# Two attention layers, each followed by an expert feed-forward with residuals

A Trainium2 kernel in raw Bass, and a series of changes to it. Each change is traced through the code, then its result is given.

The activations stay in SBUF as `X`, 16 tiles of 128 rows handled as four chunks of four tiles, and each engine runs its own program inside `nc.Block()`. For each layer the front projects Q, K and V, splits Q and K into three bf16 parts, stores them in DRAM, and SP loads them per head into the two slots each of `QS` and `KS`. Attention takes row maxima from scores in `PS` banks 0 to 3, exponentiates shifted scores in banks 4 and 5, and accumulates weighted values in banks 6 and 7. The last feed-forward scales the activations per expert with weights from `CWB` and runs 32 gate, up and down matmuls per chunk. All order across engines comes from semaphores, and `Chain` keeps the counts of `link_sem`, `var_ready` and `std_ready` across `Fori` loops.

## The inputs

The reference program's inputs, by name, type and shape:

~~~text
L0_attn_x: float32 [1, 2048, 128]
L0_attn_w_qkv: float32 [384, 128]
L0_attn_w_proj: float32 [128, 128]
L0_attn_b_proj: float32 [128]
L0_ffn_gate_w: float32 [8, 128]
L0_ffn_expert_w: float32 [8, 128, 128]
L1_attn_Wq: float32 [128, 128]
L1_attn_bq: float32 [128]
L1_attn_Wk: float32 [128, 128]
L1_attn_bk: float32 [128]
L1_attn_Wv: float32 [128, 128]
L1_attn_bv: float32 [128]
L1_attn_Wo: float32 [128, 128]
L1_attn_bo: float32 [128]
L1_ffn_w_router: float32 [128, 8]
L1_ffn_w_gating: float32 [128, 8]
L1_ffn_w_gate: float32 [8, 128, 512]
L1_ffn_w_up: float32 [8, 128, 512]
L1_ffn_w_down: float32 [8, 512, 128]
~~~

## The kernel

This version passes the check below. Parts that the changes do not touch are left out, as marked.

~~~python
import concourse.bass as bass
from concourse import mybir
from contextlib import ExitStack
FP32 = mybir.dt.float32
BF16 = mybir.dt.bfloat16
ALU = mybir.AluOpType
ACT = mybir.ActivationFunctionType
AX = mybir.AxisListType
P = 128
N = 2048
NT = N // P
C = 512
NC = N // C
TC = C // P
H = 16
HD = P // H
SCALE = HD ** -0.5
NE = 8
F = 512
FB = F // P
LN_EPS = 1e-5
MASKED = -9e15
GATE_TEMP = 0.1
PARTS = 3
ROWS = PARTS * PARTS * HD
NAT_ROWS = 96
SHIFT_ROW = 96
T_ROWS = SHIFT_ROW + PARTS
class Chain:
    def __init__(self, sem):
        self.sem, self.n, self.turn, self.per, self.start = sem, 0, None, 0, 0
    def enter(self, turn, per):
        self.turn, self.per, self.start = turn, per, self.n
    def leave(self, turns):
        assert self.n - self.start == self.per, (self.n - self.start, self.per)
        self.n, self.turn = self.start + self.per * turns, None
    def value(self):
        return self.n if self.turn is None else self.turn * self.per + self.n
def sandwich(nc, x_in, w_qkv, w_proj, b_proj, gate_w, expert_w, Wq, bq, Wk, bk, Wv, bv, Wo, bo,
             w_router, w_gating, w_gate, w_up, w_down, out):
    ctx = ExitStack()
    with ctx:
        def sb(name, shape, dt=FP32):
            return ctx.enter_context(nc.sbuf_tensor(name, shape, dt))
        sems = {}
        def sem(name):
            if name not in sems:
                sems[name] = ctx.enter_context(nc.semaphore(name))
            return sems[name]
        X = sb("X", [P, NT, P])
        XN = sb("XN", [P, NT, P])
        XT = sb("XT", [P, N])
        ON = sb("ON", [P, NT, P])
# ... lines 54 to 57 left out
        WT = sb("WT", [P, 16, P])
# ... lines 59 to 91 left out
        A = sb("A", [P, 20480])
        V = A[:, 0:2048].rearrange("p (t h d) -> p t h d", t=NT, h=H)
        VH = [A[:, 2048 + 512 * s:2560 + 512 * s].rearrange("p (t d) -> p t d", t=NT)
              for s in range(2)]
        QS = [A[:, 8192 + 1024 * s:8192 + 1024 * (s + 1)].bitcast(BF16) for s in range(2)]
        KS = [A[:, 10240 + 1024 * s:10240 + 1024 * (s + 1)].bitcast(BF16) for s in range(2)]
        QP = A[:, 12288:15360].bitcast(BF16).rearrange("p (a n) -> p a n", a=PARTS)
        KP = A[:, 15360:18432].bitcast(BF16).rearrange("p (a n) -> p a n", a=PARTS)
        QF = [A[:, 18432 + C * i:18432 + C * (i + 1)] for i in range(2)]
        QR = [A[:, 19456 + C * i:19456 + C * (i + 1)] for i in range(2)]
# ... lines 102 to 104 left out
        CWB = [A[:, 4096 * i:4096 * (i + 1)].rearrange("p (e n) -> p e n", e=NE) for i in range(2)]
        HB = [A[:, 8192 + C * i:8192 + C * (i + 1)] for i in range(4)]
        SG = [A[:, 10240 + C * i:10240 + C * (i + 1)] for i in range(4)]
        XC = [A[:, 12288 + C * i:12288 + C * (i + 1)] for i in range(2)]
        Wd = A[:, 16384:20480].rearrange("p (k h) -> p k h", h=P)
        W_Q, W_K, W_V, W_O = (0, 4), (1, 5), (2, 6), (3, 7)
        W_E = 8
        PS = ctx.enter_context(nc.psum_tensor("PS", [P, 8 * C], FP32))
        def bank(i, n=1):
            return PS[:, i * C:(i + n) * C]
        QD = [nc.dram_tensor(f"q_parts{l}", (PARTS, P, N), BF16, kind="Internal").ap() for l in range(2)]
        KD = [nc.dram_tensor(f"k_parts{l}", (PARTS, P, N), BF16, kind="Internal").ap() for l in range(2)]
        CD = nc.dram_tensor("cw_rows", (NE, N), FP32, kind="Internal").ap()
        link_sem = sem("dve_link")
        link_chain = Chain(link_sem)
        var_chain, std_chain = Chain(sem("var_ready")), Chain(sem("std_ready"))
        act_norms = [Chain(sem("var_ready")), Chain(sem("std_ready"))]
        def dve_link(dve, ins):
            link_chain.n += 1
            ins.then_inc(link_chain.sem, 1)
            dve.wait_ge(link_chain.sem, link_chain.value())
        def hold_wait():
            nc.vector.tensor_copy(held[:, 1:2], held[:, 0:1])
        def dve_norm(dve, src, ready=None):
            hold_wait()
            for t in range(TC):
                ins = nc.vector.bn_stats(stats[:, t, :], src(t))
            dve_link(dve, ins)
            hold_wait()
            for t in range(TC):
                ins = nc.vector.bn_aggr(mv[:, t, :], stats[:, t, :])
            dve_link(dve, ins)
            var_chain.n += 1
            nc.vector.tensor_scalar(var_eps[:, :], mv[:, :, 1], LN_EPS, None, ALU.add).then_inc(var_chain.sem, 1)
            std_chain.n += 1
            dve.wait_ge(std_chain.sem, std_chain.value())
            dve_link(dve, nc.vector.reciprocal(rstd[:, :], std[:, :]))
        def dve_scale(dst, src, t):
            return nc.vector.tensor_scalar(dst, src, mv[:, t, 0:1], rstd[:, t:t + 1],
                                           ALU.subtract, ALU.mult)
        def act_std(act):
            v, s = act_norms
            v.n += 1
            s.n += 1
            act.wait_ge(v.sem, v.value())
            nc.scalar.activation(std[:, :], var_eps[:, :], ACT.Sqrt).then_inc(s.sem, 1)
        def tile_of(buf, c, t):
            return buf[:, c * TC + t, :]
        def chunk_of(buf, c):
            return buf[:, bass.ds(c * TC, TC), :]
        def cols(c, t=0, n=C):
            return bass.ds(c * C + t * P, n)
        def loop(eng, chains, per, turns=NC):
            class L:
                def __enter__(s):
                    s.f = eng.Fori(0, turns)
                    i = s.f.__enter__()
                    for ch, p in zip(chains, per):
                        ch.enter(i, p)
                    return i
                def __exit__(s, *a):
                    for ch in chains:
                        if a[0] is None:
                            ch.leave(turns)
                    return s.f.__exit__(*a)
            return L()
        def key_tiles(l, c):
            return NT if l == 0 else TC * (c + 1)
        ORDER = [[0, 1, 2, 3], [0, 3, 1, 2]]
        LEAD = 2
        def max_items(l, c):
            items = []
            for t in range(TC):
                n = N if l == 0 else (TC * c + t + 1) * P
                for s, k0 in enumerate(range(0, n, 2 * C)):
                    pieces = []
                    for k in range(k0, min(k0 + 2 * C, n), C):
                        w = min(C, n - k)
                        pieces.append((k, w, l == 1 and k + w == n))
                    items.append((t, s, pieces))
            return items
        SLOTS = [[2, 2, 2, 2], [1, 1, 2, 2]]
        STEPS = [sum(key_tiles(l, c) for c in range(NC)) for l in range(2)]
        ITEMS = [sum(len(max_items(l, c)) for c in range(NC)) for l in range(2)]
        def units(l, pair_first, pair_last):
            order, res, step = ORDER[l], [], 0
            item0 = [0]
            for j in range(2 * NC + LEAD):
                item0.append(item0[-1] + len(max_items(l, order[j % NC])))
            for j in range(2 * NC):
                c = order[j % NC]
                v = j + LEAD
                ahead = None if pair_last and v >= 2 * NC else (v // NC, order[v % NC], item0[v])
                res.append((j, j // NC, c, step, ahead))
                step += key_tiles(l, c)
            return res
        def o_pos(l, c, nitems):
            at = 3
            return at, sum(1 for k in range(nitems) if k * key_tiles(l, c) // max(nitems, 1) < at)
        def m_pos(l, c):
            return 8 if key_tiles(l, c) > 8 else key_tiles(l, c)
        class Turn:
            def __init__(self, l, g):
                self.l, self.g = l, g
            def steps(self, n):
                return self.g * (2 * STEPS[self.l]) + n
            def items(self, n):
                return self.g * (2 * ITEMS[self.l]) + n
            def units(self, n):
                return self.g * (2 * NC) + n
            def heads(self, n):
                return self.g * 2 + n
        def pairs(eng, l, body):
            body(Turn(l, 0), True, False)
            with eng.Fori(1, H // 2 - 1) as g:
                body(Turn(l, g), False, False)
            body(Turn(l, H // 2 - 1), False, True)
        def asem(l, name):
            return sem(f"{name}{l}")
        def pe_max_item(pe, l, T, s, c, r, item):
            t, _, pieces = item
            if not (isinstance(T.g, int) and T.g == 0 and r < 2):
                pe.wait_ge(asem(l, "max_taken"), T.items(r - 1))
            at = (r % 2) * 2
            q = QS[s % 2][0:NAT_ROWS, c * C + t * P:c * C + (t + 1) * P]
            for n, (k, w, diag) in enumerate(pieces):
                dst = PS[:, (at + n) * C:(at + n) * C + w]
                ins = nc.tensor.matmul(dst, q, KS[s % 2][0:NAT_ROWS, k:k + w], start=True, stop=not diag)
                if diag:
                    ins = nc.tensor.matmul(dst[:, w - P:w], identb[:, :], mask_nat[:, :], start=False, stop=True)
            ins.then_inc(asem(l, "max_scores"), 1)
        def pe_max_transpose(pe, l, T, v):
            pe.wait_ge(asem(l, "max_parts_ready"), T.units(v + 1))
            dst = PS[0:PARTS * TC, (6 + v % 2) * C:(6 + v % 2) * C + P // 2].bitcast(BF16)
            nc.tensor.transpose(dst, max_parts[:, v % 2, :, :].rearrange("p a t -> p (a t)"),
                                identb[:, :]).then_inc(asem(l, "max_rows"), 1)
        def pe_attention(pe, l):
            pe.wait_ge(sem(f"v_taken{l}"), NC)
            pe.wait_ge(asem(l, "operands"), OPERANDS)
            T0 = Turn(l, 0)
            r = 0
            for v in range(LEAD):
                for item in max_items(l, ORDER[l][v]):
                    pe_max_item(pe, l, T0, 0, ORDER[l][v], r, item)
                    r += 1
                if v == 0:
                    pe_max_transpose(pe, l, T0, 0)
            def body(T, first, last):
                for j, s, c, step0, ahead in units(l, first, last):
                    nk = key_tiles(l, c)
                    items = max_items(l, ahead[1]) if ahead else []
                    opos, _ = o_pos(l, c, len(items))
                    mpos = m_pos(l, c)
                    has_o = not (first and j == 0)
                    has_m = not (last and j == 2 * NC - 1)
                    ob = (6 + j % 2) * C
                    r = 0
                    def scores(i):
                        n = step0 + i
                        if not (first and n < 2):
                            pe.wait_ge(asem(l, "exp_done"), T.steps(n - 1))
                        if i == 0:
                            pe.wait_ge(asem(l, "max_shift"), T.units(j + 1) * 48)
                        q0 = P * (i - (nk - TC)) if l == 1 and i >= nk - TC else 0
                        dst = PS[:, (4 + n % 2) * C + q0:(5 + n % 2) * C]
                        diag = l == 1 and i >= nk - TC
                        ins = nc.tensor.matmul(dst, KS[s][0:T_ROWS, i * P:(i + 1) * P],
                                               QS[s][0:T_ROWS, c * C + q0:(c + 1) * C], start=True, stop=not diag)
# ... lines 273 to 275 left out
                    def weigh(i):
                        n = step0 + i
                        pe.wait_ge(asem(l, "exp_done"), T.steps(n + 1))
                        if i == 0 and not (first and j < 2):
                            pe.wait_ge(asem(l, "o_used"), T.units(j - 1))
                        diag = l == 1 and i >= nk - TC
                        q0 = P * (i % TC) if diag and c > 0 else 0
                        src = probs_diag[:, i % TC, q0:C] if diag else probs[:, n % 4, :]
                        g = i % TC
                        nc.tensor.matmul(PS[32 * g:32 * g + 32, ob + q0:ob + C], VH[s][:, i, :], src,
                                         start=i < TC, stop=i >= nk - TC,
                                         skip_group_check=True).then_inc(asem(l, "weighed"), 1)
# ... lines 288 to 291 left out
                    for i in range(nk + 2):
                        if i == opos and has_o:
                            pe.wait_ge(asem(l, "o_copied"), T.units(j))
                            for t in range(TC):
                                ins = nc.tensor.transpose(
# ... lines 297 to 299 left out
                        if i == mpos and has_m:
                            if has_o:
                                pe.wait_ge(asem(l, "o_used"), T.units(j))
                            pe_max_transpose(pe, l, T, j + 1)
                        if i < nk:
# ... lines 305 to 316 left out
        def act_o_copy(act, l, T, j):
            n = sum(key_tiles(l, ORDER[l][u % NC]) for u in range(j + 1)) if j >= 0 else 0
            act.wait_ge(asem(l, "weighed"), T.steps(n))
            if not (isinstance(T.g, int) and T.g == 0 and j < 2):
                act.wait_ge(asem(l, "o_used"), T.units(j - 1))
            nc.scalar.copy(o_sb[:, j % 2, :], bank(6 + j % 2)).then_inc(asem(l, "o_copied"), 1)
        def act_max_copy(act, l, T, v):
            act.wait_ge(asem(l, "max_rows"), T.units(v + 1))
            if not (isinstance(T.g, int) and T.g == 0 and v < 2):
                act.wait_ge(asem(l, "max_shift"), T.units(v - 1) * 48)
            src = PS[0:PARTS * TC, (6 + v % 2) * C:(6 + v % 2) * C + P // 2].bitcast(BF16)
            nc.scalar.copy(max_row[0:PARTS * TC, v % 2, :], src).then_inc(asem(l, "max_row_copied"), 1)
        def act_attention(act, l):
            act_max_copy(act, l, Turn(l, 0), 0)
            def body(T, first, last):
                for j, s, c, step0, ahead in units(l, first, last):
                    nk = key_tiles(l, c)
                    for i in range(nk):
# ... lines 335 to 348 left out
                        nc.scalar.activation(dst, PS[:, (4 + n % 2) * C + q0:(5 + n % 2) * C], ACT.Exp,
                                             scale=SCALE).then_inc(asem(l, "exp_done"), 1)
                    if nk == m_pos(l, c) and not (last and j == 2 * NC - 1):
                        act_max_copy(act, l, T, j + 1)
            pairs(act, l, body)
            act_o_copy(act, l, Turn(l, H // 2 - 1), 2 * NC - 1)
        def dve_max_chain(dve, l, T, v):
            c = ORDER[l][v % NC]
            dve_link(dve, nc.vector.tensor_reduce(neg_max[:, :], mx[:, v % 2, :, 0:SLOTS[l][c]], AX.X, ALU.max,
                                                  negate=True))
            if not (isinstance(T.g, int) and T.g == 0 and v < 2):
                dve.wait_ge(asem(l, "max_rows"), T.units(v - 1))
            m = max_parts[:, v % 2]
            dve_link(dve, nc.vector.tensor_copy(m[:, 0, :], neg_max[:, :]))
            dve_link(dve, nc.vector.tensor_tensor(rest1[:, :], neg_max[:, :], m[:, 0, :], ALU.subtract))
            dve_link(dve, nc.vector.tensor_copy(m[:, 1, :], rest1[:, :]))
            nc.vector.tensor_tensor(m[:, 2, :], rest1[:, :], m[:, 1, :], ALU.subtract)\
                .then_inc(asem(l, "max_parts_ready"), 1)
        MAX_LINKS = 4
        def dve_reduce(dve, l, T, v, r, item):
            t, slot, pieces = item
            w = pieces[-1][0] + pieces[-1][1] - pieces[0][0]
            dve.wait_ge(asem(l, "max_scores"), T.items(r + 1))
            at = (r % 2) * 2 * C
            return nc.vector.tensor_reduce(mx[:, v % 2, t, slot:slot + 1], PS[:, at:at + w], AX.X, ALU.max)\
                .then_inc(asem(l, "max_taken"), 1)
        def dve_output(dve, l, T, j, s, c):
            dve.wait_ge(asem(l, "o_transposed"), T.units(j + 1))
            if not (isinstance(T.g, int) and T.g == 0 and j == 0):
                dve.wait_ge(asem(l, "o_used"), T.units(j))
            src = bank(6 + j % 2).rearrange("p (t g d) -> p t d g", t=TC, g=4)
            dve_link(dve, nc.vector.tensor_reduce(osum[:, :, :], src[:, :, 0:HD + 1, :], AX.X, ALU.add))
            dve_link(dve, nc.vector.reciprocal(oinv[:, :], osum[:, :, HD]))
            dst = ON[:, c * TC:(c + 1) * TC, bass.ds(T.heads(s) * HD, HD)]
            nc.vector.tensor_tensor(dst, osum[:, :, 0:HD], oinv[:, :].unsqueeze(2).broadcast_to((P, TC, HD)),
                                    ALU.mult).then_inc(asem(l, "o_used"), 1)
        OUT_LINKS = 2
        def dve_attention(dve, l):
            T0 = Turn(l, 0)
            r = 0
            for v in range(LEAD):
                for item in max_items(l, ORDER[l][v]):
# ... lines 391 to 394 left out
            def body(T, first, last):
                for j, s, c, step0, ahead in units(l, first, last):
                    items = max_items(l, ahead[1]) if ahead else []
                    _, before = o_pos(l, c, len(items))
                    pj = j - 1
                    for n in range(len(items) + 1):
                        if n == before and not (first and j == 0):
                            dve_output(dve, l, T, pj, pj // NC if pj >= 0 else -1, ORDER[l][pj % NC])
                        if n < len(items):
                            dve_reduce(dve, l, T, j + LEAD, ahead[2] + n, items[n])
# ... lines 405 to 418 left out
            dve_output(dve, l, Turn(l, H // 2 - 1), 2 * NC - 1, 1, ORDER[l][NC - 1])
        def pool_attention(pool, l):
            pool.wait_ge(sem(f"v_taken{l}"), NC)
            def values(T, s, free):
                if free:
                    pool.wait_ge(asem(l, "weighed"), T.steps((s - 1) * STEPS[l]))
                nc.gpsimd.tensor_copy(VH[s % 2][:, :, 0:HD], V[:, :, T.heads(s), :]).then_inc(asem(l, "values"), 1)
            def body(T, first, last):
                for s in range(2):
                    values(T, s, not first)
            pairs(pool, l, body)
        OPERANDS = 2 * PARTS * 16
        def sp_operands(sp, l, head, s):
            for a in range(PARTS):
                rows = slice(a * PARTS * HD, (a + 1) * PARTS * HD)
                q = bass.AP(QD[l].tensor, head * (HD * N) + a * P * N, [[0, PARTS], [N, HD], [1, N]])
                k = bass.AP(KD[l].tensor, head * (HD * N), [[P * N, PARTS], [N, HD], [1, N]])
                sp.dma_start(QS[s][rows, :], q).then_inc(asem(l, "operands"), 16)
                sp.dma_start(KS[s][rows, :], k).then_inc(asem(l, "operands"), 16)
        def sp_max_rows(sp, l, T, v):
            c, s = ORDER[l][v % NC], (v // NC) % 2
            sp.wait_ge(asem(l, "max_row_copied"), T.units(v + 1))
            for a in range(PARTS):
                dst = QS[s][SHIFT_ROW + a:SHIFT_ROW + a + 1, c * C:(c + 1) * C].rearrange("p (t n) -> p t n", t=TC)
                sp.dma_start(dst, max_row[a * TC:(a + 1) * TC, v % 2, :]).then_inc(asem(l, "max_shift"), 16)
# ... lines 444 to 447 left out
            def body(T, first, last):
                for j, s, c, step0, ahead in units(l, first, last):
                    if j % NC == 0 and not (last and s == 1):
                        if not (first and s == 0):
                            sp.wait_ge(asem(l, "weighed"), T.steps(s * STEPS[l]))
                        sp_operands(sp, l, T.heads(s + 1), (s + 1) % 2)
                    if not (last and j == 2 * NC - 1):
                        sp_max_rows(sp, l, T, j + 1)
            pairs(sp, l, body)
        def dve_front(dve, l):
# ... lines 458 to 462 left out
            with loop(dve, [link_chain], [6]) as c:
# ... lines 464 to 475 left out
                else:
                    b = bias_bc[:, 1, :].rearrange("p (h d) -> p h d", h=H).unsqueeze(1).broadcast_to((P, TC, H, HD))
                    ins = nc.vector.tensor_tensor(dst, src, b, ALU.add)
                ins.then_inc(sem(f"v_taken{l}"), 1)
        def pe_transposes(src, b):
            for t in range(TC):
                ins = nc.tensor.transpose(PS[:, b * C + t * P:b * C + (t + 1) * P], src(t), ident[:, :])
            return ins
        def pe_front(pe, l):
            for c in range(NC):
# ... lines 486 to 489 left out
                for i, w in ((0, W_Q[l]), (1, W_K[l])):
                    pe.wait_ge(sem(f"qk_biased{l}"), c * 2)
                    nc.tensor.matmul(bank(1 + i), WT[:, w, :], XT[:, cols(c)], start=True, stop=True)\
                        .then_inc(sem(f"qk_ready{l}"), 1)
                pe.wait_ge(sem(f"v_taken{l}"), c)
                for t in range(TC):
                    ins = nc.tensor.matmul(PS[:, 3 * C + t * P:3 * C + (t + 1) * P], XT[:, cols(c, t, P)],
# ... lines 497 to 512 left out
        def sp_front(sp, l):
            with sp.Fori(0, NC) as c:
                for i, (parts, dst) in enumerate(((QP, QD[l]), (KP, KD[l]))):
                    sp.wait_ge(sem(f"parts_ready{l}"), c * 2 + (i + 1))
                    sp.dma_start(dst[:, :, cols(c)].rearrange("a p n -> p a n"), parts[:, :, cols(c)])\
                        .then_inc(sem(f"parts_stored{l}"), 16)
        def pe_project(pe, l):
            pe.wait_ge(asem(l, "o_used"), H * NC)
            for c in range(NC):
                pe.wait_ge(sem(f"ot_ready{l}"), c)
                pe_transposes(lambda t: tile_of(ON, c, t), 0).then_inc(sem(f"ot_transposed{l}"), 1)
                pe.wait_ge(sem(f"ot_ready{l}"), c + 1)
                pe.wait_ge(sem(f"y_taken{l}"), c)
                for t in range(TC):
                    ins = nc.tensor.matmul(PS[:, C + t * P:C + (t + 1) * P], XT[:, cols(c, t, P)],
                                           WT[:, W_O[l], :], start=True, stop=True)
                ins.then_inc(sem(f"y_ready{l}"), 1)
        def act_project(act, l):
            with loop(act, act_norms, [1, 1]) as c:
                act.wait_ge(sem(f"ot_transposed{l}"), c + 1)
                nc.scalar.copy(XT[:, cols(c)], bank(0)).then_inc(sem(f"ot_ready{l}"), 1)
                act_std(act)
        def dve_project(dve, l):
            bias = bias_bc[:, 0 if l == 0 else 2, :].unsqueeze(1).broadcast_to((P, TC, P))
            with loop(dve, [link_chain, var_chain, std_chain], [5, 1, 1]) as c:
                dve.wait_ge(sem(f"y_ready{l}"), c + 1)
                ins = nc.vector.tensor_tensor(chunk_of(XN, c), bank(1).rearrange("p (t n) -> p t n", t=TC), bias,
                                              ALU.add)
                ins.then_inc(sem(f"y_taken{l}"), 1)
                dve.wait_ge(sem(f"y_taken{l}"), c + 1)
                dve_norm(dve, lambda t: tile_of(XN, c, t))
                dve_residual(dve, c)
        def dve_residual(dve, c):
            for t in range(TC):
                ins = dve_scale(tile_of(XN, c, t), tile_of(XN, c, t), t)
            dve_link(dve, ins)
            dve_link(dve, nc.vector.tensor_tensor(chunk_of(X, c), chunk_of(X, c), chunk_of(XN, c), ALU.add))
# ... lines 550 to 558 left out
                def bc(v):
                    return v.unsqueeze(2).broadcast_to((P, TC, NE))
# ... lines 561 to 599 left out
        def act_pick(act):
            with loop(act, act_norms, [1, 1]) as c:
                act_std(act)
            with loop(act, act_norms, [1, 1]) as c:
                act.wait_ge(sem("pick_transposed"), c + 1)
                nc.scalar.copy(XT[:, cols(c)], bank(0)).then_inc(sem("pick_xt"), 1)
                act_std(act)
        def dve_mix(dve):
            with loop(dve, [link_chain, var_chain, std_chain], [3, 1, 1]) as c:
                dve_norm(dve, lambda t: tile_of(X, c, t))
                for t in range(TC):
# ... lines 611 to 613 left out
            def bc(v):
                return v.unsqueeze(3).broadcast_to((P, NT, 2, NE))
            lg = bank(1)[:, 0:NT * 2 * NE].rearrange("p (t k e) -> p t k e", t=NT, k=2)
            dve_link(dve, nc.vector.tensor_reduce(lred[:, :, :], lg, AX.X, ALU.max))
            nc.vector.tensor_tensor(logit[:, :, :, :], lg, bc(lred[:, :, :]), ALU.subtract).then_inc(sem("mix_shifted"), 1)
            dve.wait_ge(sem("mix_exp"), 2)
            dve_link(dve, nc.vector.tensor_reduce(lred[:, :, :], expo[:, :, :, :], AX.X, ALU.add))
            dve_link(dve, nc.vector.reciprocal(linv[:, :, :], lred[:, :, :]))
            dve_link(dve, nc.vector.tensor_tensor(logit[:, :, :, :], expo[:, :, :, :], bc(linv[:, :, :]), ALU.mult))
            dve_link(dve, nc.vector.tensor_tensor(cw[:, :, :], logit[:, :, 0, :], logit[:, :, 1, :], ALU.mult))
            dve_link(dve, nc.vector.tensor_reduce(lred[:, :, 0], cw[:, :, :], AX.X, ALU.add))
            dve_link(dve, nc.vector.tensor_scalar(linv[:, :, 0], lred[:, :, 0], 1e-9, None, ALU.add))
            dve_link(dve, nc.vector.reciprocal(lred[:, :, 1], linv[:, :, 0]))
            nc.vector.tensor_tensor(cw[:, :, :], cw[:, :, :], lred[:, :, 1].unsqueeze(2).broadcast_to((P, NT, NE)),
                                    ALU.mult).then_inc(sem("mix_cw"), 1)
            with dve.Fori(0, NC // 2) as cc:
                link_chain.enter(cc, 8)
                var_chain.enter(cc, 2)
                std_chain.enter(cc, 2)
                for k in range(2):
                    dve_mix_chunk(dve, cc, k)
            for ch in (link_chain, var_chain, std_chain):
                ch.leave(NC // 2)
        def dve_mix_chunk(dve, cc, k):
            c = cc * 2 + k
            def weighted(e):
                if e == 0:
                    dve.wait_ge(sem(f"cw_loaded{k}"), cc * 16 + 16)
                if e >= 2:
                    dve.wait_ge(sem("mix_u"), c * 32 + 4 * (e - 1))
                else:
                    dve.wait_ge(sem("mix_u"), c * 32)
                nc.vector.tensor_tensor(XC[e % 2], XT[:, cols(c)], CWB[k][:, e, :], ALU.mult).then_inc(sem("mix_xc"), 1)
            weighted(0)
            for i in range(32):
                if i % FB == 0 and i // FB + 1 < NE:
                    weighted(i // FB + 1)
                dve.wait_ge(sem("mix_silu"), c * 32 + (i + 1))
                dve.wait_ge(sem("mix_u"), c * 32 + (i + 1))
                if i >= 4:
                    dve.wait_ge(sem("mix_down"), c * 32 + (i - 3))
                nc.vector.tensor_tensor(HB[i % 4], SG[i % 4], bank(4 + i % 2), ALU.mult).then_inc(sem("mix_h"), 1)
            dve.wait_ge(sem("mix_back"), c + 1)
            nc.vector.tensor_copy(chunk_of(XN, c), bank(0).rearrange("p (t n) -> p t n", t=TC)).then_inc(sem("mix_got"), 1)
            dve.wait_ge(sem("mix_got"), c + 1)
            dve_norm(dve, lambda t: tile_of(XN, c, t))
            for t in range(TC):
                ins = dve_scale(tile_of(XN, c, t), tile_of(XN, c, t), t)
            dve_link(dve, ins)
            nc.vector.tensor_tensor(chunk_of(X, c), chunk_of(X, c), chunk_of(XN, c), ALU.add).then_inc(sem("x_final"), 1)
        def act_mix(act):
            with loop(act, act_norms, [1, 1]) as c:
                act_std(act)
            with act.Fori(0, NC) as c:
                act.wait_ge(sem("mix_transposed"), c + 1)
                nc.scalar.copy(XT[:, cols(c)], bank(0)).then_inc(sem("mix_xt"), 1)
            act.wait_ge(sem("mix_shifted"), 1)
            nc.scalar.activation(expo[:, :, 0, :], logit[:, :, 0, :], ACT.Exp).then_inc(sem("mix_exp"), 1)
            nc.scalar.activation(expo[:, :, 1, :], logit[:, :, 1, :], ACT.Exp, scale=1.0 / GATE_TEMP)\
                .then_inc(sem("mix_exp"), 1)
            act.wait_ge(sem("cw_transposed"), 1)
            nc.scalar.copy(cwT[:, :], bank(0)[:, 0:P]).then_inc(sem("cw_rows"), 1)
            with loop(act, act_norms, [1, 1]) as c:
                for i in range(32):
                    act.wait_ge(sem("mix_g"), c * 32 + (i + 1))
                    if i >= 4:
                        act.wait_ge(sem("mix_h"), c * 32 + (i - 3))
                    nc.scalar.activation(SG[i % 4], bank(2 + i % 2), ACT.Silu).then_inc(sem("mix_silu"), 1)
                act.wait_ge(sem("mix_down"), c * 32 + 32)
                nc.scalar.copy(o_sb[:, 0, :], bank(6)).then_inc(sem("mix_out"), 1)
                act_std(act)
        def pe_mix(pe):
            for c in range(NC):
# ... lines 687 to 690 left out
                for t in range(TC):
                    ins = nc.tensor.matmul(PS[:, bass.ds(c * (TC * 2 * NE) + (C + t * 2 * NE), 2 * NE)],
                                           XT[:, cols(c, t, P)], rgw[:, :, :].rearrange("p k e -> p (k e)"),
                                           start=True, stop=True)
# ... lines 695 to 698 left out
            with pe.Fori(0, NC) as c:
                def down(i):
                    pe.wait_ge(sem("mix_h"), c * 32 + (i + 1))
                    if i == 0:
                        pe.wait_ge(sem("mix_out"), c)
                        pe.wait_ge(sem("wd_loaded"), 16)
                    nc.tensor.matmul(bank(6), Wd[:, i, :], HB[i % 4], start=i == 0, stop=i == 31)\
                        .then_inc(sem("mix_down"), 1)
                for i in range(32):
                    e, f = divmod(i, FB)
                    pe.wait_ge(sem("mix_silu"), c * 32 + (i - 1 if i >= 2 else 0))
                    nc.tensor.matmul(bank(2 + i % 2), Wg[:, e, f * P:(f + 1) * P], XT[:, cols(c)], start=True, stop=True)\
                        .then_inc(sem("mix_g"), 1)
                    pe.wait_ge(sem("mix_h"), c * 32 + (i - 1 if i >= 2 else 0))
                    if f == 0:
                        pe.wait_ge(sem("mix_xc"), c * NE + (e + 1))
                    nc.tensor.matmul(bank(4 + i % 2), Wu[:, e, f * P:(f + 1) * P], XC[e % 2], start=True, stop=True)\
                        .then_inc(sem("mix_u"), 1)
                    if i >= 1:
                        down(i - 1)
                down(31)
                pe.wait_ge(sem("mix_out"), c + 1)
                pe.wait_ge(sem("cw_rows"), 1)
                pe.wait_ge(sem("mix_got"), c)
                pe_transposes(lambda t: o_sb[:, 0, t * P:(t + 1) * P], 0).then_inc(sem("mix_back"), 1)
        def sp_mix(sp):
            sp.wait_ge(sem("x_transposed1"), NC)
            sp.wait_ge(asem(1, "o_used"), H * NC)
            sp.dma_start(Wd[:, :, :], w_down.rearrange("e (f p) h -> p (e f) h", p=P)).then_inc(sem("wd_loaded"), 16)
            sp.wait_ge(sem("cw_rows"), 1)
            for t in range(NT):
                sp.dma_start(CD[:, t * P:(t + 1) * P], cwT[t * NE:(t + 1) * NE, :]).then_inc(sem("cw_stored"), 16)
            sp.wait_ge(sem("cw_stored"), NT * 16)
            out_v = out[0].rearrange("(t p) d -> p t d", p=P)
            def load(c):
                if c >= 2:
                    sp.wait_ge(sem("mix_xc"), 1 + (c - 1) * NE)
                src = bass.AP(CD.tensor, c * C, [[0, P], [N, NE], [1, C]])
                sp.dma_start(CWB[c % 2], src).then_inc(sem(f"cw_loaded{c % 2}"), 16)
            load(0)
            load(1)
            for c in range(NC):
                if c + 2 < NC:
                    load(c + 2)
                sp.wait_ge(sem("x_final"), c + 1)
                sp.dma_start(out_v[:, c * TC:(c + 1) * TC, :], chunk_of(X, c)).then_inc(sem("stored"), 16)
            sp.wait_ge(sem("stored"), NC * 16)
        CONSTS, PADS = 4 + NE, 5
        block = ctx.enter_context(nc.Block())
        @block.sync
        def _(sp):
            sp.dma_start(X[:, :, :], x_in[0].rearrange("(t p) d -> p t d", p=P)).then_inc(sem("x_loaded"), 16)
            sp.dma_start(raw[:, 0:3, :], w_qkv.rearrange("(b p) c -> p b c", p=P)).then_inc(sem("w_loaded"), 16)
            for i, w in ((3, w_proj), (4, Wq), (5, Wk), (6, Wv), (7, Wo)):
                sp.dma_start(raw[:, i, :], w).then_inc(sem("w_loaded"), 16)
            sp.dma_start(raw[:, W_E:W_E + NE, :], expert_w.rearrange("e f h -> f e h")).then_inc(sem("w_loaded"), 16)
            sp.dma_start(raw_gate, gate_w).then_inc(sem("w_loaded"), 16)
            for i, b in enumerate((b_proj, bv, bo)):
                sp.dma_start(bias_bc[:, i, :], b.partition_broadcast(P)).then_inc(sem("b_loaded"), 16)
            for i, b in enumerate((bq, bk)):
                sp.dma_start(bias_qk[:, i:i + 1], b.rearrange("(p a) -> p a", a=1)).then_inc(sem("b_loaded"), 16)
            for i, w in enumerate((w_router, w_gating)):
                sp.dma_start(rgw[:, i, :], w).then_inc(sem("b_loaded"), 16)
            sp.dma_start(Wg[:, :, :], w_gate.rearrange("e h f -> h e f")).then_inc(sem("wgu_loaded"), 16)
            sp.dma_start(Wu[:, :, :], w_up.rearrange("e h f -> h e f")).then_inc(sem("wgu_loaded"), 16)
            sp_front(sp, 0)
            sp_attention(sp, 0)
            sp_front(sp, 1)
            sp_attention(sp, 1)
            sp_mix(sp)
        @block.gpsimd
        def _(pool):
            nc.gpsimd.memset(ident[:, :], 0.0).then_inc(sem("zeroed"), 1)
            nc.gpsimd.memset(identb[:, :], 0.0).then_inc(sem("zeroed"), 1)
            nc.gpsimd.memset(mask_nat[:, :], 0.0).then_inc(sem("zeroed"), 1)
            nc.gpsimd.memset(mask_t[:, :], 0.0).then_inc(sem("zeroed"), 1)
            pool.wait_ge(sem("zeroed"), 4)
            for m in (ident, identb):
                nc.gpsimd.affine_select(out=m[:, :], in_=m[:, :], compare_op=ALU.not_equal, fill=1.0, base=0,
                                        pattern=[[-1, P]], channel_multiplier=1).then_inc(sem("consts"), 1)
            nc.gpsimd.affine_select(out=mask_nat[:, :], in_=mask_nat[:, :], compare_op=ALU.is_ge, fill=MASKED, base=0,
                                    pattern=[[-1, P]], channel_multiplier=1).then_inc(sem("consts"), 1)
            nc.gpsimd.affine_select(out=mask_t[:, :], in_=mask_t[:, :], compare_op=ALU.is_ge, fill=MASKED, base=0,
                                    pattern=[[1, P]], channel_multiplier=-1).then_inc(sem("consts"), 1)
            for e in range(NE):
                nc.gpsimd.memset(tie[:, :, e], float(NE - e)).then_inc(sem("consts"), 1)
            for s in range(2):
                nc.gpsimd.memset(VH[s], 0.0).then_inc(sem("v_zeroed"), 1)
                pool.wait_ge(sem("v_zeroed"), s + 1)
                nc.gpsimd.memset(VH[s][:, :, HD], 1.0).then_inc(sem("pads"), 1)
                nc.gpsimd.memset(QS[s], 0.0).then_inc(sem("pads"), 1)
                nc.gpsimd.memset(KS[s], 0.0).then_inc(sem("ks_zeroed"), 1)
                pool.wait_ge(sem("ks_zeroed"), s + 1)
                nc.gpsimd.memset(KS[s][SHIFT_ROW:P, :], 1.0).then_inc(sem("ks_ones"), 1)
                pool.wait_ge(sem("ks_ones"), s + 1)
            nc.gpsimd.memset(probs_diag[:, :, :], 0.0).then_inc(sem("pads"), 1)
            pool.wait_ge(sem("pads"), PADS)
            pool_attention(pool, 0)
            pool_attention(pool, 1)
        @block.scalar
        def _(act):
            for b in range(4):
                act.wait_ge(sem("w_transposed"), b + 1)
                nc.scalar.copy(WT[:, 4 * b:4 * b + 4, :].rearrange("p b c -> p (b c)"), bank(b + 1))\
                    .then_inc(sem("w_ready"), 1)
            act.wait_ge(sem("w_transposed"), 5)
            nc.scalar.copy(gateT[:, :], bank(5)[:, 0:NE]).then_inc(sem("w_ready"), 1)
            act.wait_ge(sem("b_loaded"), 7 * 16)
            act_front(act, 0)
            act.wait_ge(sem("pads"), PADS)
            act_attention(act, 0)
            act_project(act, 0)
            act_pick(act)
            act_front(act, 1)
            act_attention(act, 1)
            act_project(act, 1)
            act_mix(act)
        @block.vector
        def _(dve):
            nc.vector.memset(held[:, :], 0.0).then_inc(sem("held_ready"), 1)
            dve.wait_ge(sem("held_ready"), 1)
            dve.wait_ge(sem("x_loaded"), 16)
            dve.wait_ge(sem("b_loaded"), 7 * 16)
            dve.wait_ge(sem("consts"), CONSTS)
            dve.wait_ge(sem("pads"), PADS)
            dve_front(dve, 0)
            dve_attention(dve, 0)
            dve_project(dve, 0)
            dve_pick(dve)
            dve_front(dve, 1)
            dve_attention(dve, 1)
            dve_project(dve, 1)
            dve_mix(dve)
        @block.tensor
        def _(pe):
            pe.wait_ge(sem("consts"), CONSTS)
            pe.wait_ge(sem("w_loaded"), 8 * 16)
            for b in range(4):
                for i in range(4):
                    ins = nc.tensor.transpose(PS[:, (b + 1) * C + i * P:(b + 1) * C + (i + 1) * P], raw[:, 4 * b + i, :],
                                              ident[:, :])
                ins.then_inc(sem("w_transposed"), 1)
            nc.tensor.transpose(bank(5)[:, 0:NE], raw_gate, ident[0:NE, 0:NE]).then_inc(sem("w_transposed"), 1)
            pe.wait_ge(sem("w_ready"), 5)
            pe.wait_ge(sem("b_loaded"), 7 * 16)
            pe.wait_ge(sem("pads"), PADS)
            pe.wait_ge(sem("wgu_loaded"), 32)
            pe_front(pe, 0)
            pe_attention(pe, 0)
            pe_project(pe, 0)
            pe_pick(pe)
            pe_front(pe, 1)
            pe_attention(pe, 1)
            pe_project(pe, 1)
            pe_mix(pe)
INS = ['L0_attn_x', 'L0_attn_w_qkv', 'L0_attn_w_proj', 'L0_attn_b_proj', 'L0_ffn_gate_w', 'L0_ffn_expert_w',
       'L1_attn_Wq', 'L1_attn_bq', 'L1_attn_Wk', 'L1_attn_bk', 'L1_attn_Wv', 'L1_attn_bv', 'L1_attn_Wo', 'L1_attn_bo',
       'L1_ffn_w_router', 'L1_ffn_w_gating', 'L1_ffn_w_gate', 'L1_ffn_w_up', 'L1_ffn_w_down']
def kernel(**inputs):
# ... lines 858 to 862 left out
    for name in INS:
        a = np.ascontiguousarray(inputs[name])
        arrays[f"in_{name}"] = a
        args.append(nc.dram_tensor(f"in_{name}", a.shape, mybir.dt.from_np(a.dtype), kind="ExternalInput").ap())
    out = nc.dram_tensor("out", (1, N, P), FP32, kind="ExternalOutput").ap()
# ... lines 868 to 871 left out
~~~

## The check

Each version is built for the chip and then run in the instruction-level simulator with its race detector on. The run must end, and the outputs must be finite and agree with the reference within bounds. A version can fail by a data race (a PSUM bank conflict among them), a semaphore race, a deadlock, NaN or inf, wrong values, a read of memory that it has not written, or a refusal by the build. The simulator fills memory that was never written with NaN and refuses most reads of bytes that still belong to an earlier tile.

## Change 1, to the kernel above

~~~diff
--- before.py
+++ after.py
@@ -239,7 +239,6 @@
             nc.tensor.transpose(dst, max_parts[:, v % 2, :, :].rearrange("p a t -> p (a t)"),
                                 identb[:, :]).then_inc(asem(l, "max_rows"), 1)
         def pe_attention(pe, l):
-            pe.wait_ge(sem(f"v_taken{l}"), NC)
             pe.wait_ge(asem(l, "operands"), OPERANDS)
             T0 = Turn(l, 0)
             r = 0
~~~

The change removes the wait on `v_taken` at the head of `pe_attention`, which then begins with the wait on `operands`. Two things are to be checked: whether the ACT reads of `PS` banks 1 and 2 in the front are complete before `pe_max_item` writes them, and whether DVE's last read of the value projection in bank 3 is complete before `pe_max_item` writes that bank.

`sp_front` runs on SP ahead of `sp_attention`, and its last waits are for `parts_ready{l}` at 7 and 8. The stored parts are splits of the projections read out of banks 1 and 2, so those reads precede every operand load. Six loads of 16 then bring `operands` to 96, which is `OPERANDS`. Banks 1 and 2 are free when PE passes that wait.

For bank 3, `pe.wait_ge(sem(f"v_taken{l}"), c)` stands before the value matmuls and reaches 3 on the last chunk, which covers DVE's reads of chunks 0 to 2. The fourth read ends the last turn of `dve_front` and signals through `ins.then_inc(sem(f"v_taken{l}"), 1)`, the step from 3 to 4 that the deleted line waited for. `operands` carries Q and K, not V.

In layer 0, `r` = 1 skips the `max_taken` wait, has `at` = 2, and puts keys 1536 to 2047 in bank 3. PE's write and DVE's read are unordered; the Trainium skill's PSUM page says the hardware does not arbitrate such a pair.

Verdict: it fails with a data race.

Result: the version failed with a data race.

~~~text
PsumBankConflict: PSUM bank conflict (core 0): PE WRITE(PS) and the earlier DVE READ(PS) both use PSUM bank 3, partitions 0-31, and nothing orders them: the earlier instruction is DVE instruction #101 and engine PE is only synchronized with DVE instructions through #100. Two engines may not access one 2048-byte PSUM bank within the same 32-partition quadrant at the same time, reads included and whether or not their bytes overlap (here partitions 0-127 on DVE and 0-127 on PE): the bank is one single-ported RAM per partition and the hardware does not arbitrate. On trn2 the NEFF runs to completion and NRT reports TRAINIUM_NC_ERROR_TYPE_PSUM_COLLISION (NRT_EXEC_COMPLETED_WITH_ERR, code 1004), a colliding read can return corrupted data and a colliding Activation or DVE write is mostly dropped; measured for every pairing of a PE write, an Activation read or write and a DVE read or write in one block, clean across quadrants and across banks. Order the two with a semaphore wait, or put them on different banks. (neuron-cc's scheduler fences such pairs, in a pass concourse does not run; Tile serializes the accesses to each PSUM bank.)
[cut]
~~~

## Change 2, to the kernel above

~~~diff
--- before.py
+++ after.py
@@ -627,18 +627,17 @@
             nc.vector.tensor_tensor(cw[:, :, :], cw[:, :, :], lred[:, :, 1].unsqueeze(2).broadcast_to((P, NT, NE)),
                                     ALU.mult).then_inc(sem("mix_cw"), 1)
             with dve.Fori(0, NC // 2) as cc:
-                link_chain.enter(cc, 8)
+                link_chain.enter(cc, 12)
                 var_chain.enter(cc, 2)
                 std_chain.enter(cc, 2)
                 for k in range(2):
-                    dve_mix_chunk(dve, cc, k)
+                    dve_mix_chunk(dve, cc * 2 + k, k)
             for ch in (link_chain, var_chain, std_chain):
                 ch.leave(NC // 2)
-        def dve_mix_chunk(dve, cc, k):
-            c = cc * 2 + k
+        def dve_mix_chunk(dve, c, k):
             def weighted(e):
                 if e == 0:
-                    dve.wait_ge(sem(f"cw_loaded{k}"), cc * 16 + 16)
+                    dve.wait_ge(sem("cw_loaded"), c * 16 + 16)
                 if e >= 2:
                     dve.wait_ge(sem("mix_u"), c * 32 + 4 * (e - 1))
                 else:
@@ -661,6 +660,8 @@
                 ins = dve_scale(tile_of(XN, c, t), tile_of(XN, c, t), t)
             dve_link(dve, ins)
             nc.vector.tensor_tensor(chunk_of(X, c), chunk_of(X, c), chunk_of(XN, c), ALU.add).then_inc(sem("x_final"), 1)
+            dve_link(dve, nc.vector.tensor_copy(stats[:, 0, 0:1], stats[:, 0, 0:1]))
+            dve_link(dve, nc.vector.tensor_copy(stats[:, 0, 0:1], stats[:, 0, 0:1]))
         def act_mix(act):
             with loop(act, act_norms, [1, 1]) as c:
                 act_std(act)
@@ -729,19 +730,20 @@
             for t in range(NT):
                 sp.dma_start(CD[:, t * P:(t + 1) * P], cwT[t * NE:(t + 1) * NE, :]).then_inc(sem("cw_stored"), 16)
             sp.wait_ge(sem("cw_stored"), NT * 16)
-            out_v = out[0].rearrange("(t p) d -> p t d", p=P)
-            def load(c):
-                if c >= 2:
-                    sp.wait_ge(sem("mix_xc"), 1 + (c - 1) * NE)
-                src = bass.AP(CD.tensor, c * C, [[0, P], [N, NE], [1, C]])
-                sp.dma_start(CWB[c % 2], src).then_inc(sem(f"cw_loaded{c % 2}"), 16)
-            load(0)
-            load(1)
-            for c in range(NC):
-                if c + 2 < NC:
-                    load(c + 2)
-                sp.wait_ge(sem("x_final"), c + 1)
-                sp.dma_start(out_v[:, c * TC:(c + 1) * TC, :], chunk_of(X, c)).then_inc(sem("stored"), 16)
+            with sp.Fori(0, NC // 2) as cc:
+                for k in range(2):
+                    c = cc * 2 + k
+                    sp.wait_ge(sem("mix_xc"), cc * (2 * NE) + (k - 1) * NE if k else cc * (2 * NE))
+                    src = bass.AP(CD.tensor, c * C, [[0, P], [N, NE], [1, C]])
+                    sp.dma_start(CWB[k], src).then_inc(sem("cw_loaded"), 16)
+                    sp.wait_ge(sem("cw_loaded"), c * 16 + 16)
+                    if k == 0:
+                        with_store = None
+                for k in range(2):
+                    c = cc * 2 + k
+                    sp.wait_ge(sem("x_final"), c + 1)
+                    sp.dma_start(out[0].rearrange("(t p) d -> p t d", p=P)[:, bass.ds(c * TC, TC), :], chunk_of(X, c))\
+                        .then_inc(sem("stored"), 16)
             sp.wait_ge(sem("stored"), NC * 16)
         CONSTS, PADS = 4 + NE, 5
         block = ctx.enter_context(nc.Block())
~~~

The change moves the `CWB` loads and output stores into an `sp.Fori` with one `cw_loaded` semaphore, and adds two linked self-copies of `stats` per chunk. Two things are to be checked: whether each load into `CWB[k]` follows every `weighted` read of its previous contents and precedes those of its own chunk, and whether `link_chain` advances by exactly 12 per turn with every `stats` access ordered.

`weighted` runs for `e` = 0 to 7 in each chunk, so `mix_xc` rises by 8 per chunk. SP's wait evaluates to `cc * 16` for both values of `k`: 0 on the first turn, 16 on the second, when chunks 0 and 1 have read `CWB[0]` and `CWB[1]` for the last time. SP then waits for `c * 16 + 16` after each load, so a single load is in flight on `cw_loaded`, and DVE's wait for the same 16, 32, 48 or 64 means that its own load has landed. Both loads of a turn precede the `x_final` waits, so chunk 1 is never held up by a store. Loads and reads are ordered.

`dve_norm` makes three links, the scaled tiles one, and the two new copies two: 6 per chunk, 12 per turn, as `link_chain.enter(cc, 12)` declares. The first copy comes after the linked `bn_aggr`, the last reader of `stats`. The second waits on the first, and the next `bn_stats` waits on the second, so every access to `stats` is ordered.

Verdict: it passes the check.

Result: the version passed the check.

## Change 3, to the kernel above

~~~diff
--- before.py
+++ after.py
@@ -123,14 +123,11 @@
             link_chain.n += 1
             ins.then_inc(link_chain.sem, 1)
             dve.wait_ge(link_chain.sem, link_chain.value())
-        def hold_wait():
-            nc.vector.tensor_copy(held[:, 1:2], held[:, 0:1])
+        NORM_LINKS = 4
         def dve_norm(dve, src, ready=None):
-            hold_wait()
             for t in range(TC):
                 ins = nc.vector.bn_stats(stats[:, t, :], src(t))
             dve_link(dve, ins)
-            hold_wait()
             for t in range(TC):
                 ins = nc.vector.bn_aggr(mv[:, t, :], stats[:, t, :])
             dve_link(dve, ins)
~~~

The change deletes `hold_wait` and its two calls in `dve_norm`, so `bn_stats` and `bn_aggr` directly follow the waits before them, and adds an unused `NORM_LINKS`. Two things are to be checked: whether `bn_stats` reads `src(t)` only after the wait preceding `dve_norm` is met, and whether `bn_aggr` reads `stats` only after the `link_chain` wait on `bn_stats` is met.

In `dve_project` the addition that writes `chunk_of(XN, c)` raises `y_taken`, and `dve.wait_ge(sem(f"y_taken{l}"), c + 1)` stands right before `dve_norm`. In `dve_mix_chunk` the copy into `XN` raises `mix_got`, and the wait for `c + 1` stands there likewise. In `dve_mix` the source is `X`, whose last writer in `dve_residual` ends in a `dve_link`. Each wait is in DVE's own stream, so the `bn_stats` behind it issues after it is met. The removed copy touched `held` alone, so at these calls the source is still complete when read.

`dve_link(dve, ins)` follows four `bn_stats`: the last raises `link_sem`, and DVE waits for that count before `bn_aggr`. The Trainium skill's VectorE page says that a semaphore or one intervening DVE op removes a stale same-engine read. The fourth tile has the semaphore; the first three also have a later `bn_stats` in between. `hold_wait` raised no semaphore, so the chain counts still match: three links here plus two in `dve_residual` make the declared 5. `NORM_LINKS` is never part of an instruction.

Verdict: it passes the check.

Result: the version passed the check.

## Change 4, on top of change 2

~~~diff
--- before.py
+++ after.py
@@ -627,7 +627,7 @@
             nc.vector.tensor_tensor(cw[:, :, :], cw[:, :, :], lred[:, :, 1].unsqueeze(2).broadcast_to((P, NT, NE)),
                                     ALU.mult).then_inc(sem("mix_cw"), 1)
             with dve.Fori(0, NC // 2) as cc:
-                link_chain.enter(cc, 12)
+                link_chain.enter(cc, 8)
                 var_chain.enter(cc, 2)
                 std_chain.enter(cc, 2)
                 for k in range(2):
@@ -660,8 +660,6 @@
                 ins = dve_scale(tile_of(XN, c, t), tile_of(XN, c, t), t)
             dve_link(dve, ins)
             nc.vector.tensor_tensor(chunk_of(X, c), chunk_of(X, c), chunk_of(XN, c), ALU.add).then_inc(sem("x_final"), 1)
-            dve_link(dve, nc.vector.tensor_copy(stats[:, 0, 0:1], stats[:, 0, 0:1]))
-            dve_link(dve, nc.vector.tensor_copy(stats[:, 0, 0:1], stats[:, 0, 0:1]))
         def act_mix(act):
             with loop(act, act_norms, [1, 1]) as c:
                 act_std(act)
~~~

The change removes the two linked self-copies of `stats` at the end of `dve_mix_chunk` and enters `link_chain` with 8 per turn, not 12. Two things are to be checked: whether the remaining `dve_link` calls of two chunks add up to 8, and whether the next chunk's writes to `stats`, `mv` and `rstd` are ordered after the previous chunk's reads by the links that remain.

`dve_norm` calls `dve_link` three times: after `bn_stats`, after `bn_aggr` and on the `reciprocal`. `dve_mix_chunk` adds one after the four `dve_scale` calls, which makes 4 per chunk. Two chunks per turn give 8, the number now passed to `link_chain.enter(cc, 8)`, so the assertion in `leave` holds and `turn * per` gives the right base in the second turn.

`stats` is read by `bn_aggr`, whose link DVE waits on before it goes further, so the next chunk's `bn_stats` writes after that read. `mv` is read by the `var_eps` addition and by `dve_scale`. The addition is finished once the `std_chain` wait passes, since ACT acts on its `var_ready` increment. The last `dve_scale` is linked; VectorE's queue is strict FIFO, so the three before it, which also read `mv` and `rstd`, are done by that wait too.

The deleted copies came after all these reads and touched one column of `stats`. The addition into `chunk_of(X, c)` that now ends the chunk reads `X` and `XN`, not these buffers, so each reuse stays ordered.

Verdict: it passes the check.

Result: the version passed the check.
